# A change to a kernel

A Trainium2 kernel in Tile for eight cores. Each change is traced through the code before it is run; then its result is given, and at the end why.

## The inputs

From the reference program:

~~~python
kernel_name = 'mk_adj_resnorm_d1_adj_r2_6009de'
_drawn_inputs = setup_float32
def setup_float32(seed: int=0):
    np.random.seed(seed)
    _w = jnp.asarray
    def _rec_inputs():
        import jax
        import jax.numpy as jnp
        _gk = jax.random.key(0)
        x = -0.0005207 + 1.001 * jax.random.normal(jax.random.fold_in(_gk, 1), (3327, 128), jnp.float32)
        _a = jax.random.bernoulli(jax.random.fold_in(_gk, 2), 0.00240457, (3327, 3327))
        _a = jnp.logical_or(_a, jnp.eye(3327, dtype=bool))
        _af = _a.astype(jnp.float32)
        _af = _af * jax.random.uniform(jax.random.fold_in(_gk, 3), (3327, 3327), jnp.float32, 0.05, 1)
        adj = _af
        return (x, adj)
    x, adj = _rec_inputs()
    def _L0_gnn_setup():
        import jax, jax.numpy as jnp
        import numpy as np
        D_IN = 128
        D_ATTN = 64
        STEPS = 2
        TOP_P = 0.9
        TAU = 1.0
        LN_EPS = 1e-05
        N_NODES = 4096
        def _top_p_attention(X, W1, W2, W3):
            q = X @ W1.T @ W2.T
            k = X @ W3.T
            logits = q @ k.T / TAU
            probs = jax.nn.softmax(logits, axis=-1)
            idx = jnp.argsort(-probs, axis=-1)
            sp = jnp.take_along_axis(probs, idx, axis=-1)
            cs = jnp.cumsum(sp, axis=-1)
            keep_sorted = cs - sp < TOP_P
            rows = jnp.arange(probs.shape[0])[:, None]
            mask = jnp.zeros(probs.shape, dtype=bool).at[rows, idx].set(keep_sorted)
            A = probs * mask
            return A / jnp.maximum(A.sum(-1, keepdims=True), 1e-12)
        key = jax.random.key(0)
        ks = jax.random.split(key, 8)
        N, d, da, steps = (N_NODES, D_IN, D_ATTN, STEPS)
        X = jax.random.normal(ks[0], (N, d), dtype=jnp.float32)
        S = jax.random.uniform(ks[1], (N, N), dtype=jnp.float32)
        W1 = jax.random.normal(ks[2], (da, d), dtype=jnp.float32) / np.sqrt(d)
        W2 = jax.random.normal(ks[3], (da, da), dtype=jnp.float32) / np.sqrt(da)
        W3 = jax.random.normal(ks[4], (da, d), dtype=jnp.float32) / np.sqrt(d)
        U1 = jax.random.normal(ks[5], (steps, d, d), dtype=jnp.float32) / np.sqrt(d)
        U2 = jax.random.normal(ks[6], (steps, d, d), dtype=jnp.float32) / np.sqrt(d)
        ln_g = jnp.ones((d,), dtype=jnp.float32)
        ln_b = jnp.zeros((d,), dtype=jnp.float32)
        return {'X': X, 'S': S, 'W1': W1, 'W2': W2, 'W3': W3, 'U1': U1, 'U2': U2, 'ln_g': ln_g, 'ln_b': ln_b}
    _L0_gnn_all = _L0_gnn_setup()
    _L0_gnn_in = {k: v for k, v in _L0_gnn_all.items() if k in ('W1', 'W2', 'W3', 'U1', 'U2', 'ln_g', 'ln_b')}
    del _L0_gnn_all
    return {'x': x, 'adj': adj, 'L0_gnn_W1': _L0_gnn_in['W1'], 'L0_gnn_W2': _L0_gnn_in['W2'], 'L0_gnn_W3': _L0_gnn_in['W3'], 'L0_gnn_U1': _L0_gnn_in['U1'], 'L0_gnn_U2': _L0_gnn_in['U2'], 'L0_gnn_ln_g': _L0_gnn_in['ln_g'], 'L0_gnn_ln_b': _L0_gnn_in['ln_b']}
def setup_float32(seed=0):
    import zlib
    import numpy as np
    out = dict(_drawn_inputs(seed))
    spreads = {'L0_gnn_ln_g': (1.0, 0.2), 'L0_gnn_ln_b': (0.0, 0.1)}
    factors = {}
    for name, (base, spread) in spreads.items():
        noise = np.random.default_rng([zlib.crc32(name.encode()), seed]).standard_normal(out[name].shape)
        drawn = base * np.exp(spread * noise) if base else spread * noise
        out[name] = jnp.asarray(drawn.astype(out[name].dtype))
    for name, factor in factors.items():
        out[name] = (out[name] * factor).astype(out[name].dtype)
    return out
def setup_inputs():
    return {k: jnp.asarray(v).astype(jnp.bfloat16) for k, v in setup_float32(0).items()}
~~~

## The kernel

This version passes the check below. Parts that the changes do not touch are left out, as marked.

~~~python
from contextlib import ExitStack
import concourse.bass as bass
import concourse.tile as tile
from concourse import mybir
from concourse.masks import make_identity, make_upper_triangular
F32 = mybir.dt.float32
BF16 = mybir.dt.bfloat16
F16 = mybir.dt.float16
I32 = mybir.dt.int32
ALU = mybir.AluOpType
ACTF = mybir.ActivationFunctionType
AX = mybir.AxisListType
ENG = mybir.EngineType
N = 3327
R = 416
NP = 3328
CW = 208
BITS = 10
HBITS = 9
LOG_LO = -10.43
LOG_SPAN = 10.5
LO_VAL = 2.954e-05
SLACK = 0.0085
AUG = 256.0
HSCALE = 16384.0
LN_HSCALE = 9.704060527839234
GATHERS = ((), (0,), (1,), (), (3,), (4, 2), (), (6,), (7, 5), (), (9,), (10, 8), (11, 12))
FILL = [
    ((1, 2), (3, 4), (0,)),
    ((4, 3), (5, 6), (1, 2, 3)),
    ((5, 6), (7, 8), (4,)),
    ((7, 8), (9, 10), (5, 6)),
    ((9, 10), (11, 12), (8, 7)),
    ((12, 11), (), (9, 11, 10)),
    ((), (), (12,)),
]
DVE_MULT = (3, 8, 11)
BASES = [c * R for c in range(7)] + [N - R]
ITILES = [(384, 32), (0, 128), (128, 128), (256, 128)]
def input_shard_spec():
    return {}
def kernel(tc, ins, outs):
    nc = tc.nc
    x, adj = ins["x"], ins["adj"]
    W1, W2, W3 = ins["L0_gnn_W1"], ins["L0_gnn_W2"], ins["L0_gnn_W3"]
    U1, U2 = ins["L0_gnn_U1"], ins["L0_gnn_U2"]
    ln_g, ln_b = ins["L0_gnn_ln_g"], ins["L0_gnn_ln_b"]
    out = outs[0]
    with ExitStack() as st:
        cp = st.enter_context(tc.tile_pool(name="const", bufs=1))
        wk = st.enter_context(tc.tile_pool(name="work", bufs=5))
        sm = st.enter_context(tc.tile_pool(name="small", bufs=4))
        psA = st.enter_context(tc.tile_pool(name="psA", bufs=2, space=bass.MemoryType.PSUM))
        psH = st.enter_context(tc.tile_pool(name="psH", bufs=1, space=bass.MemoryType.PSUM))
        psB = st.enter_context(tc.tile_pool(name="psB", bufs=2, space=bass.MemoryType.PSUM))
        def ct(name, shape, dt=BF16):
            return cp.tile(shape, dt, name=name)
        def big():
            return psA.tile([128, 2, 512], F32, name="big")
        def hbig():
            return psH.tile([128, 2, 512], F32, name="hbig")
        def bank():
            return psB.tile([128, 512], F32, name="acc")
        def one(ap):
            return ap.rearrange("p (o r) -> p o r", o=1)
        why = "rank in 0..7 gives 0..2911"
        XT = ct("XT", [128, NP])
        W1s = ct("W1s", [64, 128])
        W2s = ct("W2s", [64, 64])
        W3s = ct("W3s", [64, 128])
        xo = ct("xo", [128, 4, 130])
        nc.scalar.dma_start(W3s[:], W3[:, :])
        nc.scalar.dma_start(W2s[:], W2[:, :])
        nc.scalar.dma_start(W1s[:], W1[:, :])
        nc.sync.dma_start_transpose(out=one(XT[:, 0:1248]), in_=x[0:1248, :])
        nc.sync.dma_start_transpose(out=one(XT[:, 1248:2912]), in_=x[1248:2912, :])
        nc.sync.dma_start_transpose(out=one(XT[:, 2912:NP]), in_=x[N - R:N, :])
        nc.scalar.preload_act_table_set("natural_log_exp_and_others")
        pida = nc.scalar.partition_id()
        basea = nc.s_assert_within(nc.scalar.snap(pida * R - (pida + 1) // 8), 0, N - R, skip_runtime_bounds_check_because=why)
        XO = ct("XO", [128, R])
        nc.scalar.dma_start_transpose(out=one(XO[:]), in_=x[bass.ds(basea, R), :])
        nc.scalar.dma_start(xo[:, 1:4, 0:128], x[bass.ds(basea, 384), :].rearrange("(s p) d -> p s d", p=128))
        nc.scalar.dma_start(xo[0:32, 0, 0:128], x[bass.ds(basea + 384, 32), :])
        pid = nc.sync.partition_id()
        base = nc.s_assert_within(nc.sync.snap(pid * R - (pid + 1) // 8), 0, N - R, skip_runtime_bounds_check_because=why)
        psched = ExitStack()
        psched.enter_context(tc.manual_schedule(engines={ENG.Pool}))
        kT = [ct("kT0", [128, 8, R], F16), ct("kT1", [128, 8, R], F16)]
        qT = [ct("qT0", [128, R], F16), ct("qT1", [128, R], F16)]
        kL = [ct("kL0", [128, 256], F16), ct("kL1", [128, 256], F16)]
        W3T = ct("W3T", [128, 128])
        nc.vector.memset(W3T[:, 64:128], 0.0)
        WqT = ct("WqT", [128, 128], F16)
        nc.vector.memset(WqT[:, 64:128], 0.0)
        negone = ct("negone", [128, 1], F32)
# ... lines 97 to 99 left out
        make_identity(nc, ident[:])
        kb = ct("kb", [128, 1], F32)
        nc.gpsimd.memset(kb[:], 0.0)
        nc.gpsimd.memset(kb[64:67, :], -wstep)
        nc.gpsimd.memset(kb[64:66, :], AUG)
        nc.gpsimd.memset(xo[32:64, 0, :], 0.0)
        nc.gpsimd.memset(xo[64:128, 0, :], 0.0)
        nc.gpsimd.memset(xo[:, :, 128:129], 1.0)
        nc.gpsimd.memset(xo[:, 1:4, 129:130], 0.0)
        nc.gpsimd.memset(xo[0:32, 0, 129:130], 0.0)
        identH = ct("identH", [128, 128], F16)
        nc.gpsimd.tensor_copy(identH[:], ident[:])
        identF = ct("identF", [128, 128], F32)
# ... lines 113 to 122 left out
        nc.gpsimd.memset(zz[:, 0], 1.0)
        qaug = [ct("qaug0", [128, 4, 67], F16), ct("qaug1", [128, 4, 67], F16)]
        zero1 = ct("zero1", [1, 512])
        nc.gpsimd.memset(zero1[:], 0.0)
# ... lines 127 to 130 left out
        def halves(dt=F32):
            return [psA.tile([128, 2, 512 if dt is F32 else 1024], dt, name="big") for _ in range(2)]
        def project(dst, w, src):
            pa, pb = halves()
            m = w.shape[1]
            nc.tensor.matmul(pa[0:m, 0, 0:256], w, src[:, 0:256], start=True, stop=True)
            nc.tensor.matmul(pb[0:m, 0, 0:R - 256], w, src[:, 256:R], start=True, stop=True)
            nc.vector.tensor_copy(dst[0:m, 0:256], pa[0:m, 0, 0:256])
            nc.scalar.copy(dst[0:m, 256:R], pb[0:m, 0, 0:R - 256])
        def transposed(rows, dst, evac=None):
            if evac is None:
                pa, pb = halves(BF16)
            else:
                pa = pb = psA.tile([128, 2, 1024], BF16, name="big")
            for i in (1, 2, 3, 0):
                o, m = ITILES[i]
                p, o2 = (pa, o) if pa is pb or o < 256 else (pb, o - 256)
                nc.tensor.transpose(p[:, 0, o2:o2 + m], rows(i), ident[0:m, 0:m])
            if evac is None:
                nc.vector.tensor_copy(dst[:, 0:256], pa[:, 0, 0:256])
                nc.scalar.copy(dst[:, 256:R], pb[:, 0, 0:R - 256])
            else:
                evac(dst[:, 0:R], pa[:, 0, 0:R])
        with tc.manual_schedule(engines={ENG.PE, ENG.DVE, ENG.Activation}):
            pw = psB.tile([128, 1024], BF16, name="acc")
            nc.tensor.transpose(pw[:, 64:128], W3s[:], ident[0:64, 0:64])
            nc.vector.tensor_copy(W3T[:, 0:64], pw[:, 64:128])
            pks = [big(), big(), hbig()]
            def kchunk(c):
                nc.tensor.matmul(pks[c // 2][:, c % 2, 0:R], W3T[:], XT[:, R * c:R * c + R], start=True, stop=True)
            for c in range(3):
                kchunk(c)
            nc.tensor.transpose(pw[0:64, 0:64], W2s[:], ident[0:64, 0:64])
            W2T = ct("W2T", [64, 64])
            nc.vector.tensor_copy(W2T[:], pw[0:64, 0:64])
            nc.vector.tensor_scalar(kT[0][:, 0:2, :], pks[0][:, :, 0:R], kb[:], None, op0=ALU.add)
            kchunk(3)
            pw2_ = bank()
            nc.tensor.matmul(pw2_[:, 0:64], W1s[:], W2T[:], start=True, stop=True)
            nc.scalar.copy(WqT[:, 0:64], pw2_[:, 0:64])
            nc.scalar.activation(kT[0][:, 2:4, :], pks[1][:, :, 0:R], ACTF.Identity, bias=kb[:])
            kchunk(4)
            kchunk(5)
            nc.vector.tensor_scalar(kT[0][:, 4:6, :], pks[2][:, :, 0:R], kb[:], None, op0=ALU.add)
            pq = bank()
            nc.tensor.matmul(pq[:, 0:R], WqT[:], XO[:], start=True, stop=True)
            nc.scalar.copy(qT[0][:], pq[:, 0:R])
            pks.append(big())
            kchunk(6)
            kchunk(7)
            nc.scalar.activation(kT[0][:, 6:8, :], pks[3][:, :, 0:R], ACTF.Identity, bias=kb[:])
        rT = ct("rT", [128, 25, R])
        rTl = ct("rTl", [128, 9, R])
        for c in range(8):
            b = BASES[c]
            nc.sync.dma_start_transpose(out=rT[:, 3 * c:3 * c + 3, :], in_=adj[bass.ds(base, R), b:b + 384])
            o = b + 384 - 32 * (c % 4)
            nc.sync.dma_start_transpose(out=rTl[:, c:c + 1, :], in_=adj[bass.ds(base, R), o:o + 128])
        U1T = ct("U1T", [128, 256])
        U2T = ct("U2T", [128, 256])
        nc.sync.dma_start_transpose(out=one(U1T[:]), in_=U1[:, :, :].rearrange("n a b -> (n a) b"))
        nc.sync.dma_start_transpose(out=one(U2T[:]), in_=U2[:, :, :].rearrange("n a b -> (n a) b"))
        xp = ct("xp", [128, 3, 128])
        nc.sync.dma_start(xp[:].rearrange("p s d -> p (s d)"), x[bass.ds(base, 384), :].rearrange("(p s) d -> p (s d)", s=3))
        gb = ct("gb", [128, 2, 128])
        nc.sync.dma_start(gb[:, 0, :], ln_g[:].rearrange("(o d) -> o d", o=1).broadcast_to([128, 128]))
        nc.sync.dma_start(gb[:, 1, :], ln_b[:].rearrange("(o d) -> o d", o=1).broadcast_to([128, 128]))
        iota1 = ct("iota1", [128, 2, 64], F16)
        nc.gpsimd.iota(iota1[:], pattern=[[0, 2], [1, 64]], base=1, channel_multiplier=0, allow_small_or_imprecise_dtypes=True)
        tri = ct("tri", [128, 128])
        make_upper_triangular(nc, tri[:], val=1.0, diag=False)
        onesB = ct("onesB", [128, 128])
        nc.gpsimd.memset(onesB[:], 1.0)
        onesH = ct("onesH", [64, 128], F16)
        nc.gpsimd.memset(onesH[:], 1.0)
        valid = ct("valid", [128, 4], F32)
# ... lines 207 to 217 left out
        J = ct("J", [128, 128], F16)
        nc.gpsimd.tensor_tensor(J[:, 0:64], identF[:, 0:64], identF[:, 64:128], op=ALU.add)
        nc.gpsimd.tensor_copy(J[:, 64:128], J[:, 0:64])
        nc.gpsimd.memset(qaug[0][32:64, 0, :], 0.0)
        for a in (kL[0][:], kL[1][:], kT[1][:].rearrange("p c l -> p (c l)")):
            nc.gpsimd.memset(a[64:128, :], 0.0)
            nc.gpsimd.memset(a[64:67, :], -wstep)
            nc.gpsimd.memset(a[64:66, :], AUG)
        ams = [ct(f"am{i}", [128, 2 * R], F16) for i in range(5)]
        nc.gpsimd.memset(rT[:, 24, :], 0.0)
        nc.gpsimd.memset(rTl[:, 8, :], 0.0)
# ... lines 229 to 233 left out
        nc.gpsimd.memset(payL[:, :, 129:130], 0.0)
        kTl = ct("kTl", [64, R], F16)
        XAT = [ct("XAT0", [128, 512]), ct("XAT1", [128, 512])]
        XFT = [ct("XFT0", [128, 512]), ct("XFT1", [128, 512])]
        for a in XAT + XFT:
            nc.gpsimd.memset(a[:, R:], 0.0)
        for c in range(7):
# ... lines 241 to 244 left out
        nc.gpsimd.dma_start(xg1[:, 22:24, 0:128], x[b + 128:b + 384, :].rearrange("(s p) d -> p s d", p=128))
        nc.gpsimd.dma_start(xg1[0:128, 24, 0:128], x[0:1664, :].rearrange("(c l) d -> c l d", l=R)[:, 384:416, :])
        nc.gpsimd.dma_start(xg1[0:96, 25, 0:128], x[1664:2912, :].rearrange("(c l) d -> c l d", l=R)[:, 384:416, :])
        nc.gpsimd.dma_start(xg1[96:128, 25, 0:128], x[N - 32:N, :])
        rest = [ct("rest0", [128, 8, 130]), ct("rest1", [128, 8, 130])]
        for a in rest:
            nc.gpsimd.memset(a[:], 0.0)
        for c in range(8):
            r = 32 * (c % 4)
            nc.gpsimd.tensor_copy(rest[0][r:r + 32, c, :], xg1[r:r + 32, 24 + c // 4, :])
        junkV = [ct(f"junkV{i}", [128, 128], BF16) for i in range(4)]
        junkA = ct("junkA", [128, 2, R], BF16)
        junkR = ct("junkR", [128, 4 * R], BF16)
        junkH = ct("junkH", [128, 4 * R], BF16)
        cexp = ct("cexp", [128, 4, 16, 8], F32)
        Eh = ct("Eh", [128, 4, R], F32)
        EhT = ct("EhT", [128, 26, 64], F16)
        amh = ct("amh", [128, 26, 64], F16)
        negm = ct("negm", [128, 4], F32)
        nbt = ct("nbt", [128, 4], F32)
        Tz = ct("Tz", [128, 4], F32)
        nbp = ct("nbp", [128, 4], F32)
        nbk = ct("nbk", [128, 4], F32)
        lof = ct("lof", [128, 4], F32)
        tcl = ct("tcl", [128, 4], F32)
        flag = ct("flag", [128, 4], F32)
        flagB = ct("flagB", [128, 4])
        keepf = ct("keepf", [128, 4], F32)
        rkf = ct("rkf", [128, 4], F16)
        cntI = ct("cntI", [1, 1], I32)
        brk = ct("brk", [128, 2, 4], F32)
        sc4 = ct("sc4", [128, 4, 4])
        diag = ct("diag", [128, 4, 128], F16)
        rscale = ct("rscale", [128, R], F32)
        zrow = [ct("zrow0", [1, 390]), ct("zrow1", [1, 390])]
        Pt = ct("Pt", [128, 4, 128], F16)
        PT = ct("PT", [64, 512], F16)
        nc.gpsimd.memset(PT[:, R:], 0.0)
        qhT = ct("qhT", [128, 64], F16)
        nc.gpsimd.memset(qhT[64:128, :], 0.0)
        thr = ct("thr", [128, 64], F16)
        xht = ct("xht", [128, 64])
        hrow = ct("hrow", [64, 128])
        groups = [list(range(8))]
        def slot_k(n, s, k=128):
            if s < 24:
                o = (s // 3) * R + 128 * (s % 3)
                return kT[n][:].rearrange("p c l -> p (c l)")[0:k, o:o + 128]
            return kL[n][0:k, 128 * (s - 24):128 * (s - 24) + 128]
        def logits(dst, rows, lhs, kc, c):
            last = c == 7
            nc.tensor.matmul(dst, lhs, kc, start=True, stop=not last)
            if last:
                nc.tensor.matmul(dst[:, 0:1], ones1[:, 0:rows], neg1[:], start=False, stop=True)
        def acc_tiles(zr, banks):
            accM, accL = banks
            for a in banks:
                nc.tensor.matmul(a[:, 0:260], zero1[:, 0:128], zr[:, 0:260], start=True, stop=False)
            return accM, accL, [accM[:, 0:130], accM[:, 130:260], accL[:, 0:130], accL[:, 130:260]]
        def dens(accs, floor):
            accM, accL = accs
            d = sm.tile([128, 4], F32, name="d")
            for h, a in enumerate(accs):
                nc.vector.tensor_scalar(d[:, 2 * h:2 * h + 2], a[:, 0:260].rearrange("p (t f) -> p t f", t=2)[:, :, 128], floor, None, op0=ALU.max)
            nc.vector.reciprocal(d[:], d[:])
            return d, [accM[0:32, 0:128], accM[:, 130:258], accL[:, 0:128], accL[:, 130:258]]
        def accumulate(acc, s, lhs, rhs):
            for i, (o, m) in enumerate(ITILES):
                nc.tensor.matmul(acc[i], lhs(o), rhs, start=False, stop=(s == 25 and i % 2 == 1))
        def diffuse(n, xs, rest, own):
            accM, accL, acc = acc_tiles(zrow[n], (bank(), bank()))
            for i, (o, m) in enumerate(ITILES):
                nc.tensor.matmul(acc[i], ident[0:m, :], own(i), start=False, stop=False)
            rf = rT[:].rearrange("p s l -> p (s l)")
            lf = rTl[:].rearrange("p s l -> p (s l)")
            for s in range(24):
                accumulate(acc, s, lambda o: rf[:, R * s + o:R * s + o + 128], xs(s))
            for c in range(8):
                for i, (o, m) in enumerate(ITILES):
                    nc.tensor.matmul(acc[i], lf[:, R * c + o:R * c + o + 128], rest[:, c, :], start=False, stop=(c == 7 and i % 2 == 1))
            return accM, accL
        def finishF(accs, pay, state=None, part=(0, 1, 2, 3)):
            if state is None or "dF" not in state:
                d, acc = dens(accs, 1e-30)
                if state is not None:
                    state["dF"] = (d, acc)
            else:
                d, acc = state["dF"]
            for i in part:
                m = ITILES[i][1]
                nc.scalar.activation(pay(i), acc[i], ACTF.Copy, scale=d[0:m, i:i + 1])
        def row_phase(n, xs, rest, own):
            kc, q = kT[n], qT[n]
            GA, GC = slice(0, 3), slice(3, 4)
            def mx(gs, k):
                nc.vector.tensor_reduce(out=negm[:, gs], in_=nmx[:, gs, :], op=ALU.min, axis=AX.X)
                dz = sm.tile([128, k, 4], F32, name=f"dz{k}")
                nc.vector.tensor_tensor(dz[:], negm[:, gs].unsqueeze(2).broadcast_to([128, k, 4]), nmx[:, gs, :], op=ALU.subtract)
                return dz
            def zsum(gs, k, dz):
                nc.vector.tensor_tensor(dz[:], dz[:], zz[:, gs, :], op=ALU.mult)
                zt = sm.tile([128, k], F32, name=f"zt{k}")
                nc.vector.tensor_reduce(out=zt[:], in_=dz[:], op=ALU.add, axis=AX.X)
                nc.vector.tensor_scalar(Tz[:, gs], zt[:], 0.9, None, op0=ALU.mult)
                return zt
            pis, fds = {}, {}
            bias = {2: negone}
            def setup(g0, k):
                pis[g0] = sm.tile([128, k], F32, name=f"pi{g0}")
                nc.gpsimd.tensor_scalar(pis[g0][:], negm[:, g0:g0 + k], -1.0, LOG_LO + LOG_SPAN / 2, op0=ALU.mult, op1=ALU.add)
            def aug(gs):
                nc.gpsimd.tensor_scalar(nbk[:, gs], negm[:, gs], 1.0 / wstep, -LOG_LO / wstep, op0=ALU.mult, op1=ALU.add)
                nc.gpsimd.tensor_scalar(nbp[:, gs], negm[:, gs], 1.0 / AUG, -LOG_LO / AUG, op0=ALU.mult, op1=ALU.add)
                nc.gpsimd.tensor_copy(qaug[n][:, gs, 64], nbp[:, gs])
                nc.gpsimd.tensor_tensor(qaug[n][:, gs, 65], nbp[:, gs], qaug[n][:, gs, 64], op=ALU.subtract)
            def probe(g0, k, fd=None):
                if fd is None:
                    fd = sm.tile([128, k], F32, name=f"fd{g0}")
                fds[g0] = fd
                for j in range(k):
                    t = g0 + j
                    nc.vector.scalar_tensor_tensor(
                        junkV[t][:], cand[:, t, :, :].rearrange("p c e -> p (c e)"), pis[g0][:, j:j + 1],
                        cexp[:, t, :, :].rearrange("p c e -> p (c e)"), op0=ALU.is_gt, op1=ALU.mult, accum_out=fd[:, j:j + 1])
            def step(g0, k, b):
# ... lines 370 to 372 left out
                np_ = sm.tile([128, k], F32, name=f"pi{g0}")
                if k == 1:
                    sg = sm.tile([128, 1], F32, name=f"sg{g0}")
                    nc.scalar.activation(sg[:], fds[g0][:], ACTF.Sign, bias=bias[g0][:])
                    nc.scalar.activation(np_[:], sg[:], ACTF.Identity, bias=pi[:], scale=w / 2)
                else:
                    pm = sm.tile([128, k], F32, name=f"pm{g0}")
                    nc.gpsimd.tensor_scalar(pm[:], pi[:], -(w if last else w / 2), None, op0=ALU.add)
                    bw = sm.tile([128, k], F32, name=f"bw{g0}")
# ... lines 382 to 386 left out
            with tc.manual_schedule(engines={ENG.PE, ENG.DVE, ENG.Activation}):
                pk4 = sm.tile([128, 34], F32, name="pk4")
                later = {}
                def finish(t, g, pl):
                    if t == 0:
                        nc.vector.tensor_reduce(out=pk4[:, 32:33], in_=pk4[:, 0:32], op=ALU.max, axis=AX.X, negate=True)
                        nc.scalar.activation(junkA[:], pl[:, :, 0:R], ACTF.Exp, bias=pk4[:, 32:33], scale=1.0, accum_out=pk4[:, 33:34])
                        return
                    nc.vector.tensor_reduce(out=nmx[:, t, g:g + 1], in_=cand[:, t, 4 * g:4 * g + 4, 0], op=ALU.max, axis=AX.X, negate=True)
                    nc.scalar.activation(junkA[:], pl[:, :, 0:R], ACTF.Exp, bias=nmx[:, t, g:g + 1], scale=1.0,
                                         accum_out=zz[:, t, g:g + 1])
                    if t == 1 and g == 3:
                        p3 = bank()
                        for j in range(4):
                            nc.tensor.matmul(p3[0:32, 34 * j:34 * j + 34], identF[:, 32 * j:32 * j + 32], pk4[:], start=True, stop=True)
                        p3v = p3[0:32, 0:136].rearrange("p (c e) -> p c e", c=4)
                        nc.scalar.copy(cand[0:32, 0, :, :].rearrange("p (c f) e -> p c (f e)", c=4), p3v[:, :, 0:32])
                        nc.scalar.copy(nmx[0:32, 0, :], p3v[:, :, 32])
                        nc.scalar.copy(zz[0:32, 0, :], p3v[:, :, 33])
                    elif t == 2 and g == 1:
                        pr_ = bank()
                        for i, (o, m) in enumerate(ITILES):
                            nc.tensor.matmul(pr_[0:m, 64 * i:64 * i + 64], q[0:64, o:o + m], identH[0:64, 0:64], start=True, stop=True)
                        nc.scalar.copy(qaug[n][:, 1:4, 0:64], pr_[:, 64:256].rearrange("p (t d) -> p t d", t=3))
                        nc.scalar.copy(qaug[n][0:32, 0, 0:64], pr_[0:32, 0:64])
                    elif t == 3 and g == 0:
                        later["dz"] = mx(GA, 3)
                        nc.scalar.activation(later["dz"][:], later["dz"][:], ACTF.Exp)
                        setup(0, 2)
                        setup(2, 1)
                        aug(GA)
                    elif t == 3 and g == 1:
                        zsum(GA, 3, later["dz"])
                        later["ln"] = sm.tile([128, 3], F32, name="lnT")
                        nc.scalar.activation(later["ln"][:], Tz[:, GA], ACTF.Ln)
                    elif t == 3 and g == 2:
                        nc.vector.tensor_tensor(nbt[:, GA], negm[:, GA], later["ln"][:], op=ALU.subtract)
                        for j in range(3):
                            nc.scalar.activation(cexp[:, j, :, :], cand[:, j, :, :], ACTF.Exp, bias=nbt[:, j:j + 1], scale=1.0)
# ... lines 426 to 449 left out
                for b in range(BITS):
                    if b + 1 == BITS:
                        w = LOG_SPAN / 2 ** BITS
                        fd2 = sm.tile([128, 2], F32, name="fd23")
                        pm2 = sm.tile([128, 2], F32, name="pm23")
                        bw2 = sm.tile([128, 2], F32, name="bw23")
# ... lines 456 to 470 left out
                    if b == 0:
                        zt = zsum(GC, 1, dzC)
                        bias[3] = sm.tile([128, 1], F32, name="nTz")
# ... lines 474 to 491 left out
        def ranks(pr):
            nc.tensor.matmul(pr[:, 0:4], tri[:], flagB[:], start=True, stop=False)
            for j in range(1, 4):
                nc.tensor.matmul(pr[:, j:4], onesB[:], flagB[:, 0:4 - j], start=False, stop=(j == 3))
            for j in range(4):
                nc.tensor.matmul(pr[:, 8:9], onesB[:], flagB[:, j:j + 1], start=(j == 0), stop=(j == 3))
            nc.scalar.activation(sc4[:, 0:2, :], brk[:], ACTF.Exp)
            nc.vector.tensor_copy(sc4[:, 2, :], Tz[:])
            nc.vector.scalar_tensor_tensor(rkf[:], pr[:, 0:4], 1.0, flagB[:], op0=ALU.add, op1=ALU.mult)
            nc.vector.tensor_tensor(sc4[:, 3, :], Tz[:], sc4[:, 2, :], op=ALU.subtract)
        def counts(pr):
            nc.vector.tensor_copy(cntI[:], pr[0:1, 8:9])
        class Scales:
            def __init__(self):
                self.fl = sm.tile([128, 4], F32, name="fl")
                self.es = sm.tile([128, 4], F32, name="es")
            def probes(self, ts):
                for t in ts:
                    nc.vector.scalar_tensor_tensor(
                        junkV[t][:], cand[:, t, :, :].rearrange("p c e -> p (c e)"), lof[:, t:t + 1],
                        cexp[:, t, :, :].rearrange("p c e -> p (c e)"), op0=ALU.is_gt, op1=ALU.mult, accum_out=self.fl[:, t:t + 1])
            def shift(self):
                sh = sm.tile([128, 4], F32, name="sh")
                nc.vector.tensor_tensor(sh[:], lof[:], negm[:], op=ALU.add)
                nc.vector.tensor_scalar(keepf[:], flagB[:], -1.0, HSCALE, op0=ALU.add, op1=ALU.mult)
                nc.scalar.activation(self.es[:], sh[:], ACTF.Exp)
            def total(self):
                nc.vector.tensor_tensor(self.fl[:, 0:3], self.fl[:, 0:3], Tz[:, 0:3], op=ALU.mult)
            def floor(self):
                nc.vector.tensor_scalar(self.fl[:], self.fl[:], 1e-12, -1.0, op0=ALU.max, op1=ALU.mult)
            def invert(self):
                nc.vector.reciprocal(self.fl[:], self.fl[:])
            def keep(self):
                nc.vector.tensor_tensor(self.es[:], self.es[:], keepf[:], op=ALU.mult)
            def finish(self):
                nc.vector.tensor_tensor(self.fl[:], self.fl[:], self.es[:], op=ALU.mult)
            def diagonals(self, pool):
                for t, (o, m) in enumerate(ITILES):
                    if pool:
                        nc.gpsimd.tensor_scalar(diag[:, t, :], identH[:], self.fl[:, t:t + 1], None, op0=ALU.mult)
                    else:
                        nc.scalar.activation(diag[:, t, :], identH[:], ACTF.Copy, scale=self.fl[:, t:t + 1])
            def spread(self, ps):
                for t, (o, m) in enumerate(ITILES):
                    nc.tensor.matmul(ps[:, o:o + m], onesB[0:m, :], diag[0:m, t, 0:m], start=True, stop=True)
                nc.scalar.activation(rscale[:], ps[:, 0:R], ACTF.Copy, scale=1.0 / HSCALE)
        def main_pass(n, xs, alloc_acc):
            state, tiles = {}, {}
            def front(sp, alloc=big):
                pl = alloc()
                for h in range(2):
                    nc.tensor.matmul(pl[:, h, 0:R], slot_k(n, 2 * sp + h), qT[n][:], start=True, stop=True)
                ep = wk.tile([128, 2 * R], F16, name="ep")
                nc.scalar.activation(ep[:].rearrange("p (h l) -> p h l", h=2), pl[:, :, 0:R], ACTF.Exp)
                tiles[sp] = ep
            def compare(sp):
                mk = wk.tile([128, 2 * R], F16, name="mk")
                nc.vector.tensor_scalar(mk[:], tiles[sp][:], 1.0, None, op0=ALU.is_ge)
                tiles[sp] = (tiles[sp], mk)
            def mask(sp, eng=nc.vector):
                if not isinstance(tiles[sp], tuple):
                    compare(sp)
                ep, mk = tiles[sp]
                am = ams[sp % 5]
                eng.tensor_tensor(am[:, 0:2 * R], ep[:], mk[:], op=ALU.mult)
            def gather(sp):
                if sp == 0:
                    state["acc"] = alloc_acc()
                am = ams[sp % 5]
                for h in range(2):
                    t = 2 * sp + h
                    nc.tensor.matmul(state["acc"][:, 0:R], xs(t)[:, 0:128], am[:, R * h:R * h + R], start=(t == 0), stop=(t == 25))
            return state, front, compare, mask, gather
        def hard_rows(n, xs, proj, fill, ph=None):
# ... lines 566 to 569 left out
            for t, (o, m) in enumerate(ITILES):
                nc.tensor.matmul(ph[0:66, 1, 0:64], qaug[n][0:m, t, 0:66], Pt[0:m, t, 0:64], start=(t == 0), stop=(t == 3))
            for t, (o, m) in enumerate(ITILES):
                nc.tensor.matmul(ph[:, 0, 0:4], Pt[0:m, t, :], sc4[0:m, :, t], start=(t == 0), stop=(t == 3))
            nc.vector.tensor_copy(qhT[0:66, :], ph[0:66, 1, 0:64])
            br = sm.tile([128, 2], F32, name="br")
            nc.vector.tensor_scalar(br[:], ph[:, 0, 0:2], LO_VAL, None, op0=ALU.max)
            for g in range(2):
                pe_ = big()
                for h in range(2):
                    for hh in range(2):
                        c = 4 * hh + 2 * g + h
                        logits(pe_[64 * hh:64 * hh + 64, h, 0:R], 64, qhT[:], kT[n][:, c, :], c)
                nc.scalar.activation(Eh[:, 2 * g:2 * g + 2, :], pe_[:, :, 0:R], ACTF.Exp, bias=lnh[:, 0:1])
            th = sm.tile([128, 1], F32, name="th")
            nc.vector.tensor_copy(th[:], ph[:, 0, 3:4])
            nc.vector.tensor_tensor(th[:], th[:], ph[:, 0, 2:3], op=ALU.add)
            code = sm.tile([128, 2], F32, name="code")
            nc.vector.tensor_copy(code[:], br[:].bitcast(I32))
            Wt = sm.tile([128, HBITS + 1], F32, name="Wt")
            nc.vector.tensor_tensor(Wt[:, HBITS:HBITS + 1], code[:, 1:2], code[:, 0:1], op=ALU.subtract)
            nc.vector.tensor_scalar(Wt[:, 0:HBITS], pw2[:], Wt[:, HBITS:HBITS + 1], None, op0=ALU.mult)
            pi = sm.tile([128, 1], I32, name="pih")
            nc.vector.tensor_tensor(pi[:], code[:, 0:1], Wt[:, 0:1], op=ALU.add)
            fill(-1)
            ef = Eh[:].rearrange("p c l -> p (c l)")
            for k in range(HBITS):
                fd = sm.tile([128, 1], F16, name="fdh")
                nc.vector.scalar_tensor_tensor(junkH[:], ef, pi[:].bitcast(F32), ef, op0=ALU.is_gt, op1=ALU.mult, accum_out=fd[:])
                nc.tensor.matmul(ph[:, 0, 16 + k:17 + k], J[:], fd[:], start=True, stop=True)
                pm = sm.tile([128, 1], F32, name="pmh")
                last = k + 1 == HBITS
                nc.vector.tensor_tensor(pm[:], pi[:], Wt[:, (k if last else k + 1):(k + 1 if last else k + 2)], op=ALU.subtract)
                fill(k)
                if k == 4:
                    pT = psA.tile([128, 2, 1024], F16, name="big")
                    for t, (o, m) in enumerate(ITILES):
                        nc.tensor.transpose(pT[0:64, 0, o:o + m], Pt[0:m, t, 0:64], identH[0:m, 0:m])
                    nc.scalar.copy(PT[:, 0:R], pT[0:64, 0, 0:R])
                if k in (5, 6):
                    s0, s1 = (0, 16) if k == 5 else (16, 26)
                    pe_ = big()
                    pf = pe_[:].rearrange("p a b -> p (a b)")
                    for s in range(s0, s1):
                        nc.tensor.matmul(pf[:, 64 * (s - s0):64 * (s - s0) + 64], slot_k(n, s), qhT[:], start=True, stop=True)
                    nc.scalar.activation(EhT[:, s0:s1, :], pf[:, 0:64 * (s1 - s0)].rearrange("p (s r) -> p s r", r=64), ACTF.Exp, bias=lnh[:, 1:2])
                bw = sm.tile([128, 1], F32, name="bwh")
                nc.vector.tensor_scalar(bw[:], ph[:, 0, 16 + k:17 + k], th[:], Wt[:, k:k + 1], op0=ALU.is_ge, op1=ALU.mult)
                pi = sm.tile([128, 1], I32, name="pih")
                nc.vector.tensor_tensor(pi[:], bw[:], pm[:], op=ALU.add)
            npi = sm.tile([128, 1], F32, name="npi")
            ra = sm.tile([128, 1], F32, name="ra")
            sa = sm.tile([128, 1], F32, name="sa")
            nc.scalar.activation(npi[:], pi[:].bitcast(F32), ACTF.Copy, scale=-1.0)
            nc.scalar.activation(junkR[:], ef, ACTF.Relu, bias=npi[:], accum_out=ra[:])
            nc.scalar.activation(junkR[:], ef, ACTF.Sign, bias=npi[:], accum_out=sa[:])
            dg = sm.tile([64, 64], F16, name="dg")
            nc.vector.tensor_scalar(dg[:], identF[0:64, 0:64], pi[0:64].bitcast(F32), HSCALE, op0=ALU.mult, op1=ALU.mult)
            nc.tensor.matmul(ph[:, 1, 64:128], onesH[:], dg[:], start=True, stop=True)
            nc.vector.tensor_copy(thr[:], ph[:, 1, 64:128])
            pieces = ((0, 7, nc.vector), (7, 14, nc.vector), (14, 20, nc.vector), (20, 26, nc.gpsimd))
            for s0, s1, eng in pieces[3:] + pieces[:3]:
                nc.vector.tensor_tensor(amh[:, s0:s1, :], EhT[:, s0:s1, :], thr[:].unsqueeze(1).broadcast_to([128, s1 - s0, 64]), op=ALU.is_ge)
                eng.tensor_tensor(amh[:, s0:s1, :], amh[:, s0:s1, :], EhT[:, s0:s1, :], op=ALU.mult)
            first, final = pieces[0][0], pieces[2][1] - 1
            def weighted(p):
                for s in range(pieces[p][0], pieces[p][1]):
                    nc.tensor.matmul(ph[:, 1, 128:192], xs(s)[:, 0:128], amh[:, s, :], start=(s == first), stop=(s == final))
            for p in (0, 3, 1, 2):
                weighted(p)
            ks = sm.tile([128, 1], F16, name="ks")
            nc.vector.tensor_scalar(sa[:], sa[:], 4.0 * R, 0.5, op0=ALU.add, op1=ALU.mult)
            nc.vector.scalar_tensor_tensor(ks[:], sa[:], pi[:].bitcast(F32), ra[:], op0=ALU.mult, op1=ALU.add)
            nc.vector.tensor_copy(xht[:], ph[:, 1, 128:192])
            nc.tensor.matmul(ph[:, 0, 32:33], J[:], ks[:], start=True, stop=True)
            nc.tensor.matmul(ph[0:64, 1, 192:320], xht[:], proj, start=True, stop=True)
            d = sm.tile([64, 1], F32, name="dh")
            nc.vector.tensor_scalar(d[:], ph[0:64, 0, 32:33], HSCALE, 1e-12, op0=ALU.mult, op1=ALU.max)
            nc.vector.reciprocal(d[:], d[:])
            nc.vector.tensor_scalar(hrow[:], ph[0:64, 1, 192:320], d[:], None, op0=ALU.mult)
        def perm(t, s):
            return t[:, s:s + 382:3] if s < 3 else t[:, 384:512]
        def count():
            return nc.values_load(cntI[0:1, 0:1], min_val=0, max_val=R, skip_runtime_bounds_check_because="a count of 416 flags")
        def pay(w):
            return lambda i: (payM[:, w, i - 1, 0:128] if i else payL[:, w, 0:128])
        def nothing(k=0):
            pass
        def xs1(s):
            return xg1[:, s, :]
        nc.gpsimd.tensor_copy(kL[0][0:64, :].rearrange("p (c l) -> p c l", c=8), kT[0][0:64, :, 384:416])
        facc, last_pool = row_phase(0, xs1, rest[0], lambda i: xo[0:ITILES[i][1], i, :])
        with tc.manual_schedule(engines={ENG.DVE, ENG.PE, ENG.Activation}):
            mstate, front, compare, mask, gather = main_pass(0, xs1, bank)
            sc = Scales()
            sc.shift()
            sc.probes(range(4))
            sc.total()
            front(0)
            pr = hbig()[:, 0, :]
            ranks(pr)
            sc.floor()
            counts(pr)
            sc.keep()
            sc.invert()
            front(1)
            compare(0)
            sc.finish()
            fstate = {}
            finishF(facc, pay(1), fstate, (0, 1))
            front(2, hbig)
            for sp in range(13):
                if sp < 10:
                    front(sp + 3, hbig if sp % 3 == 2 else big)
                if sp < 12:
                    compare(sp + 1)
                mask(sp, nc.gpsimd if sp in (2, 5, 8) else nc.vector)
                for t in GATHERS[sp]:
                    gather(t)
                if sp == 2:
                    finishF(facc, pay(1), fstate, (2, 3))
                elif sp == 5:
                    sc.diagonals(True)
                elif sp == 10:
                    sc.spread(bank())
            nc.vector.tensor_tensor(XAT[0][:, 0:R], mstate["acc"][:, 0:R], rscale[:], op=ALU.mult)
        cnt = count()
# ... lines 697 to 705 left out
        p = psA.tile([128, 2, 1024], BF16, name="big")
# ... lines 707 to 713 left out
        with tc.issue_after(last_pool.ins):
            with tc.collective(replica_groups=groups, shared_outs=[kT[1][0:64], gM[:], gL[:]], sems=3) as cc:
# ... lines 716 to 718 left out
                cc.remote_dma_broadcast_einops(gL[:], payL[:].rearrange("p w f -> p (w f)"), remote_sem=s2, repeat="R p f -> S p R f")
                cc.wait_inc(s0, 16, acquire=[kT[1][0:64]])
                cc.wait_inc(s1, 16, acquire=[gM[:]])
                cc.wait_inc(s2, 16, acquire=[gL[:]])
# ... lines 723 to 725 left out
        psched.close()
        nc.gpsimd.tensor_copy(kL[1][0:64, :].rearrange("p (c l) -> p c l", c=8), kT[1][0:64, :, 384:416])
        xl2 = ct("xl2", [128, 2, 130])
        for c in range(8):
# ... lines 730 to 736 left out
        def xs2(w):
            def f(s):
                if s < 24:
                    o = 390 * w + 130 * (s % 3)
                    return gM[:, s // 3, o:o + 130]
                return xl2[:, s - 24, :]
            return f
        rowsF = ct("rowsF", [128, 4, 128])
        def rF(i):
            return rowsF[0:ITILES[i][1], i, :]
        facc, _ = row_phase(1, xs2(1), rest[1], lambda i: payM[:, 1, i - 1, :] if i else payL[:, 1, :])
        sched = ExitStack()
        sched.enter_context(tc.manual_schedule(engines={ENG.DVE, ENG.PE, ENG.Activation}))
        ph = hbig()
        pr = ph[:, 0, 480:512]
        ranks(pr)
        sc = Scales()
        mstate, front, compare, mask, gather = main_pass(1, xs2(0), bank)
        zs = [None, None]
        state = {}
        def zterms(h, terms):
            for a, u in terms:
                for j in range(2):
                    s = 2 * h + j
                    lhs = (xp[:, s, :] if s < 3 else xo[:, 0, 0:128]) if a is None else perm(a, s)
                    nc.tensor.matmul(zs[h][:, 128 * j:128 * j + 128], ident[:] if a is None else lhs, lhs if a is None else u, start=False, stop=False)
        Z0 = [(None, None), (XFT[0], U1T[:, 0:128]), (XAT[0], U2T[:, 0:128]), (XFT[1], U1T[:, 128:256])]
        Z1 = [(XAT[1], U2T[:, 128:256])]
        def fill(k):
            if k == -2:
                front(0)
            elif k == -1:
                compare(0)
                mask(0, nc.gpsimd)
                counts(pr)
                sc.shift()
                sc.probes((0, 1, 2, 3))
                front(1)
                front(2)
            elif k < 7:
                masks, fronts, gathers = FILL[k]
                if k == 0:
                    sc.total()
                    sc.floor()
                    finishF(facc, rF)
                for sp in masks:
                    if sp == 1:
                        sc.invert()
                    mask(sp, nc.vector if sp in DVE_MULT else nc.gpsimd)
                    if sp == 1:
                        sc.keep()
                    elif sp == 2:
                        sc.finish()
                for i in range(max(len(fronts), len(gathers))):
                    for sp in gathers[i:i + 1]:
                        gather(sp)
                    for sp in fronts[i:i + 1]:
                        front(sp)
                if k == 0:
                    cnts.append(count())
                if k == 1:
                    sc.diagonals(False)
                elif k == 2:
                    transposed(rF, XFT[1], nc.scalar.copy)
                elif k == 3:
                    sc.spread(big()[:, 0, :])
                    transposed(pay(1), XFT[0], nc.scalar.copy)
            elif k == 7:
                nc.vector.tensor_tensor(XAT[1][:, 0:R], mstate["acc"][:, 0:R], rscale[:], op=ALU.mult)
                for h in range(2):
                    zs[h] = bank()
                    nc.tensor.matmul(zs[h][:, 0:256], zero1[:, 0:128], zero1[:, 0:256], start=True, stop=False)
                    zterms(h, Z0)
            elif k == 8:
                zterms(0, Z1)
                zterms(1, Z1)
        cnts = []
        hard_rows(1, xs2(0), U2T[:, 128:256], fill, ph)
        cnt = cnts[0]
        for s in range(4):
            nc.tensor.matmul(zs[s // 2][:, 128 * (s % 2):128 * (s % 2) + 128], perm(PT, s), hrow[:], start=False, stop=(s % 2 == 1))
        sched.close()
        with tc.If(cnt > 64):
            with tc.For_i(0, 6, 1):
                nc.vector.tensor_scalar(rkf[:], rkf[:], -64.0, None, op0=ALU.add)
                hard_rows(1, xs2(0), U2T[:, 128:256], nothing)
                for s in range(4):
                    nc.tensor.matmul(zs[s // 2][:, 128 * (s % 2):128 * (s % 2) + 128], perm(PT, s), hrow[:], start=False, stop=True, skip_group_check=True)
        tln = ct("tln", [128, 4, 128], F32)
        wln = ct("wln", [128, 4, 128], F16)
        y = ct("y", [128, 4, 128])
        def hz(i):
            return zs[i // 2][:, 128 * (i % 2):128 * (i % 2) + 128]
        def wz(i):
            return wln[:, i, :]
        def moments(src, i, mv):
            bst = sm.tile([128, 6], F32, name="bst")
            nc.vector.bn_stats(bst[:], src(i))
            return lambda: nc.vector.bn_aggr(mv[:, i, :], bst[:])
        def inverse(mv, rs, a, b):
            nc.scalar.activation(rs[:, a:b], mv[:, a:b, 1], ACTF.Ln, bias=epsT[:], scale=1.0)
            nc.scalar.activation(rs[:, a:b], rs[:, a:b], ACTF.Exp, scale=-0.5)
        def centre(i):
            nc.vector.scalar_tensor_tensor(tln[:, i, :], hz(i), mv1[:, i, 0:1], gb[:, 0, :], op0=ALU.subtract, op1=ALU.mult)
        def residual(i):
            nc.vector.scalar_tensor_tensor(wln[:, i, :], tln[:, i, :], rs1[:, i:i + 1], xb[:, i, :], op0=ALU.mult, op1=ALU.add)
        def normal(i):
            nc.vector.tensor_scalar(y[:, i, :], wln[:, i, :], mv2[:, i, 0:1], rs2[:, i:i + 1], op0=ALU.subtract, op1=ALU.mult)
        mv1, mv2 = ct("mv1", [128, 4, 2], F32), ct("mv2", [128, 4, 2], F32)
        rs1, rs2 = ct("rs1", [128, 4], F32), ct("rs2", [128, 4], F32)
        with tc.manual_schedule(engines={ENG.DVE, ENG.Activation}):
# ... lines 848 to 872 left out
            nmr = sm.tile([128, 1], F32, name="nmr")
# ... lines 874 to 890 left out
        def rows_view(c0, c1, a):
            v = out[R * c0:R * c1, :].rearrange("(c l) d -> c l d", l=R)[:, 0:384, :]
            return v.rearrange("c (p s) d -> p c (s d)", s=3)[a]
# ... lines 894 to 902 left out
~~~

## The check

Each version is built for the chip and then run in the instruction-level simulator with its race detector on. The run must end, and the outputs must be finite and agree with the reference within bounds. A version can fail by a data race, a semaphore race, a deadlock, NaN or inf, wrong values, a read of memory that it has not written, or a refusal by the build. The simulator fills memory that was never written with NaN and refuses most reads of bytes that still belong to an earlier tile. Tile gives a tile its slot at its first write; tiles of one tag take their slots in the order in which the code first writes them, while other ready work may be reordered; a deadlock over slots is found when the kernel is built.

## Change 1, to the kernel above

~~~diff
--- before.py
+++ after.py
@@ -26,15 +26,15 @@
 LN_HSCALE = 9.704060527839234
 GATHERS = ((), (0,), (1,), (), (3,), (4, 2), (), (6,), (7, 5), (), (9,), (10, 8), (11, 12))
 FILL = [
-    ((1, 2), (3, 4), (0,)),
-    ((4, 3), (5, 6), (1, 2, 3)),
-    ((5, 6), (7, 8), (4,)),
+    ((1, 2), (3, 4), ()),
+    ((3, 4), (5, 6), (0, 1, 2)),
+    ((5, 6), (7, 8), (3, 4)),
     ((7, 8), (9, 10), (5, 6)),
-    ((9, 10), (11, 12), (8, 7)),
-    ((12, 11), (), (9, 11, 10)),
+    ((9, 10), (11, 12), (7, 8)),
+    ((11, 12), (), (9,)),
+    ((), (), (10, 11)),
     ((), (), (12,)),
 ]
-DVE_MULT = (3, 8, 11)
 BASES = [c * R for c in range(7)] + [N - R]
 ITILES = [(384, 32), (0, 128), (128, 128), (256, 128)]
 def input_shard_spec():
@@ -79,7 +79,7 @@
         pida = nc.scalar.partition_id()
         basea = nc.s_assert_within(nc.scalar.snap(pida * R - (pida + 1) // 8), 0, N - R, skip_runtime_bounds_check_because=why)
         XO = ct("XO", [128, R])
-        nc.scalar.dma_start_transpose(out=one(XO[:]), in_=x[bass.ds(basea, R), :])
+        owna = nc.s_assert_within(nc.scalar.snap(pida * R), 0, NP - R, skip_runtime_bounds_check_because="rank in 0..7 gives 0..2912")
         nc.scalar.dma_start(xo[:, 1:4, 0:128], x[bass.ds(basea, 384), :].rearrange("(s p) d -> p s d", p=128))
         nc.scalar.dma_start(xo[0:32, 0, 0:128], x[bass.ds(basea + 384, 32), :])
         pid = nc.sync.partition_id()
@@ -158,23 +158,25 @@
             pks = [big(), big(), hbig()]
             def kchunk(c):
                 nc.tensor.matmul(pks[c // 2][:, c % 2, 0:R], W3T[:], XT[:, R * c:R * c + R], start=True, stop=True)
-            for c in range(3):
-                kchunk(c)
+            kchunk(0)
+            kchunk(1)
+            nc.vector.tensor_scalar(kT[0][:, 0:2, :], pks[0][:, :, 0:R], kb[:], None, op0=ALU.add)
+            kchunk(2)
             nc.tensor.transpose(pw[0:64, 0:64], W2s[:], ident[0:64, 0:64])
             W2T = ct("W2T", [64, 64])
-            nc.vector.tensor_copy(W2T[:], pw[0:64, 0:64])
-            nc.vector.tensor_scalar(kT[0][:, 0:2, :], pks[0][:, :, 0:R], kb[:], None, op0=ALU.add)
+            nc.scalar.copy(W2T[:], pw[0:64, 0:64])
             kchunk(3)
             pw2_ = bank()
             nc.tensor.matmul(pw2_[:, 0:64], W1s[:], W2T[:], start=True, stop=True)
             nc.scalar.copy(WqT[:, 0:64], pw2_[:, 0:64])
+            nc.scalar.copy(XO[:], XT[:, bass.ds(owna, R)])
             nc.scalar.activation(kT[0][:, 2:4, :], pks[1][:, :, 0:R], ACTF.Identity, bias=kb[:])
             kchunk(4)
             kchunk(5)
-            nc.vector.tensor_scalar(kT[0][:, 4:6, :], pks[2][:, :, 0:R], kb[:], None, op0=ALU.add)
             pq = bank()
             nc.tensor.matmul(pq[:, 0:R], WqT[:], XO[:], start=True, stop=True)
-            nc.scalar.copy(qT[0][:], pq[:, 0:R])
+            nc.vector.tensor_copy(qT[0][:], pq[:, 0:R])
+            nc.vector.tensor_scalar(kT[0][:, 4:6, :], pks[2][:, :, 0:R], kb[:], None, op0=ALU.add)
             pks.append(big())
             kchunk(6)
             kchunk(7)
@@ -254,7 +256,6 @@
             nc.gpsimd.tensor_copy(rest[0][r:r + 32, c, :], xg1[r:r + 32, 24 + c // 4, :])
         junkV = [ct(f"junkV{i}", [128, 128], BF16) for i in range(4)]
         junkA = ct("junkA", [128, 2, R], BF16)
-        junkR = ct("junkR", [128, 4 * R], BF16)
         junkH = ct("junkH", [128, 4 * R], BF16)
         cexp = ct("cexp", [128, 4, 16, 8], F32)
         Eh = ct("Eh", [128, 4, R], F32)
@@ -617,17 +618,11 @@
                 nc.vector.tensor_scalar(bw[:], ph[:, 0, 16 + k:17 + k], th[:], Wt[:, k:k + 1], op0=ALU.is_ge, op1=ALU.mult)
                 pi = sm.tile([128, 1], I32, name="pih")
                 nc.vector.tensor_tensor(pi[:], bw[:], pm[:], op=ALU.add)
-            npi = sm.tile([128, 1], F32, name="npi")
-            ra = sm.tile([128, 1], F32, name="ra")
-            sa = sm.tile([128, 1], F32, name="sa")
-            nc.scalar.activation(npi[:], pi[:].bitcast(F32), ACTF.Copy, scale=-1.0)
-            nc.scalar.activation(junkR[:], ef, ACTF.Relu, bias=npi[:], accum_out=ra[:])
-            nc.scalar.activation(junkR[:], ef, ACTF.Sign, bias=npi[:], accum_out=sa[:])
             dg = sm.tile([64, 64], F16, name="dg")
             nc.vector.tensor_scalar(dg[:], identF[0:64, 0:64], pi[0:64].bitcast(F32), HSCALE, op0=ALU.mult, op1=ALU.mult)
             nc.tensor.matmul(ph[:, 1, 64:128], onesH[:], dg[:], start=True, stop=True)
             nc.vector.tensor_copy(thr[:], ph[:, 1, 64:128])
-            pieces = ((0, 7, nc.vector), (7, 14, nc.vector), (14, 20, nc.vector), (20, 26, nc.gpsimd))
+            pieces = ((0, 7, nc.vector), (7, 13, nc.vector), (13, 18, nc.vector), (18, 26, nc.gpsimd))
             for s0, s1, eng in pieces[3:] + pieces[:3]:
                 nc.vector.tensor_tensor(amh[:, s0:s1, :], EhT[:, s0:s1, :], thr[:].unsqueeze(1).broadcast_to([128, s1 - s0, 64]), op=ALU.is_ge)
                 eng.tensor_tensor(amh[:, s0:s1, :], amh[:, s0:s1, :], EhT[:, s0:s1, :], op=ALU.mult)
@@ -635,16 +630,16 @@
             def weighted(p):
                 for s in range(pieces[p][0], pieces[p][1]):
                     nc.tensor.matmul(ph[:, 1, 128:192], xs(s)[:, 0:128], amh[:, s, :], start=(s == first), stop=(s == final))
+            def sums(p):
+                for s in range(pieces[p][0], pieces[p][1]):
+                    nc.tensor.matmul(ph[0:64, 0, 32:33], amh[:, s, :], xs(s)[:, 128:129], start=(s == first), stop=(s == final))
             for p in (0, 3, 1, 2):
                 weighted(p)
-            ks = sm.tile([128, 1], F16, name="ks")
-            nc.vector.tensor_scalar(sa[:], sa[:], 4.0 * R, 0.5, op0=ALU.add, op1=ALU.mult)
-            nc.vector.scalar_tensor_tensor(ks[:], sa[:], pi[:].bitcast(F32), ra[:], op0=ALU.mult, op1=ALU.add)
+                sums(p)
             nc.vector.tensor_copy(xht[:], ph[:, 1, 128:192])
-            nc.tensor.matmul(ph[:, 0, 32:33], J[:], ks[:], start=True, stop=True)
             nc.tensor.matmul(ph[0:64, 1, 192:320], xht[:], proj, start=True, stop=True)
             d = sm.tile([64, 1], F32, name="dh")
-            nc.vector.tensor_scalar(d[:], ph[0:64, 0, 32:33], HSCALE, 1e-12, op0=ALU.mult, op1=ALU.max)
+            nc.vector.tensor_scalar(d[:], ph[0:64, 0, 32:33], 1e-12, None, op0=ALU.max)
             nc.vector.reciprocal(d[:], d[:])
             nc.vector.tensor_scalar(hrow[:], ph[0:64, 1, 192:320], d[:], None, op0=ALU.mult)
         def perm(t, s):
@@ -773,35 +768,32 @@
                 sc.probes((0, 1, 2, 3))
                 front(1)
                 front(2)
-            elif k < 7:
+            elif k < 8:
                 masks, fronts, gathers = FILL[k]
-                if k == 0:
-                    sc.total()
-                    sc.floor()
-                    finishF(facc, rF)
-                for sp in masks:
-                    if sp == 1:
-                        sc.invert()
-                    mask(sp, nc.vector if sp in DVE_MULT else nc.gpsimd)
-                    if sp == 1:
-                        sc.keep()
-                    elif sp == 2:
-                        sc.finish()
+                steps = {0: (sc.total, sc.floor), 1: (sc.invert, sc.keep)}.get(k, ())
+                for i in range(2):
+                    for f in steps[i:i + 1]:
+                        f()
+                    for sp in masks[i:i + 1]:
+                        mask(sp, nc.gpsimd)
+                if k == 1:
+                    sc.finish()
                 for i in range(max(len(fronts), len(gathers))):
                     for sp in gathers[i:i + 1]:
                         gather(sp)
                     for sp in fronts[i:i + 1]:
                         front(sp)
                 if k == 0:
+                    finishF(facc, rF)
                     cnts.append(count())
-                if k == 1:
+                elif k == 2:
                     sc.diagonals(False)
-                elif k == 2:
                     transposed(rF, XFT[1], nc.scalar.copy)
                 elif k == 3:
+                    transposed(pay(1), XFT[0], nc.scalar.copy)
+                elif k == 4:
                     sc.spread(big()[:, 0, :])
-                    transposed(pay(1), XFT[0], nc.scalar.copy)
-            elif k == 7:
+            if k == 7:
                 nc.vector.tensor_tensor(XAT[1][:, 0:R], mstate["acc"][:, 0:R], rscale[:], op=ALU.mult)
                 for h in range(2):
                     zs[h] = bank()
~~~

### Trace

1. The hunks in order.
 - `FILL`: gathers regrouped, an eighth row added, `DVE_MULT` dropped. Touches `ams`, tags `ep`/`mk`/`big`, and the accumulator bank.
 - `XO`: its transpose DMA is replaced by `owna`, a scalar register value of at most 2912.
 - Projection: `kT[0][:, 0:2]` moves up, `W2T` goes to ScalarE, `XO` is copied from `XT`, `qT[0]` goes to VectorE. Touches tags `big`, `hbig`, `acc`.
 - `junkR` is dropped.
 - `hard_rows` tail: `npi`, `ra`, `sa`, `ks` are dropped; `pieces` becomes 7/6/5/8; `sums` writes `ph[0:64, 0, 32:33]`; `d` is rescaled.
 - `fill`: scale steps are woven among masks; `finishF`, `diagonals` and `spread` move; `k < 8`, then `if k == 7`.

2. Does the `XO` copy read the right columns? `XT[:, 0:2912]` holds nodes 0..2911, and `XT[:, 2912:NP]` holds `x[N - R:N]`, nodes 2911..3326. Rank 0 reads 0..415, rank 3 reads 1248..1663 and rank 7 reads 2912..3327, which are nodes 2911..3326. The old source was `basea` = pida*416 - (pida+1)//8, so 2911 for rank 7: the same nodes. The end 2912+416 = 3328 is the width of `XT`. All three transposes write `XT` before this read in code order, and Tile's tracking makes the copy wait. The offset is a multiple of 832 bytes, aligned for BF16, and only the free offset is dynamic. ScalarE may read and write SBUF, and the value was snapped on that same engine. Closed.

3. Do the projection's slots form a cycle? Tag `acc` has two slots: `pw`, then `pw2_`; `pq` needs the slot of `pw`. Its last reader is now `nc.scalar.copy(W2T[:], pw[0:64, 0:64])`, which precedes in ScalarE order. ScalarE then runs `WqT`, `XO`, and chunks 2-3. TensorE does chunk 2, the W2 transpose, chunk 3, the W1 product, chunks 4-5, then `pq`. Each wait points to something earlier in code. `pks.append(big())` reuses `pks[0]`, whose read follows chunk 1 and precedes it. VectorE's `qT[0]` copy waits for `pq`, which needs no later VectorE work. `kb` is filled by GpSimd before. No cycle.

4. Can the new `FILL` overwrite an `ams` buffer too early? Before the rounds, mask 0 writes slot 0. k=0 masks 1, 2; k=1 masks 3, 4, then gathers 0, 1, 2. k=2 masks 5 and 6 into slots 0 and 1, whose gathers 0 and 1 came at k=1; it then gathers 3, 4. k=3 masks 7 and 8 into slots 2 and 3 after gathers 2 and 3, and gathers 5, 6. k=4 masks 9 and 10 into slots 4 and 0 after 4 and 5, and gathers 7, 8. k=5 masks 11 and 12 into slots 1 and 2 after 6 and 7, and gathers 9. k=6 gathers 10, 11, and k=7 gathers 12. Each reuse follows its reader in code, so Tile can insert the wait. The order is 0..12: `start` at t=0 comes first and `stop` at t=25 last.

5. The `ep` and `mk` slots: at k=0, masks 1 and 2 precede fronts 3 and 4; at k=2, masks 5 and 6 precede fronts 7 and 8. At most three `ep` tiles are unread, against five slots. `mask` runs `compare` on VectorE, then multiplies on GpSimd; all operands are in SBUF. Good.

6. The accumulator bank: does `gather(0)` take a bank of `facc` before it is read? `finishF(facc, rF)` is at the end of k=0, and `gather(0)` is now at k=1, so the releasing reads come first in code. At k=7, `gather(12)` runs, then `XAT[1]` reads the accumulator, then `zs` takes two banks: the other old `facc` bank, and the accumulator's bank after that read. `rscale` comes from `spread` at k=4, and `diag` at k=2 after `finish` at k=1.

7. Control flow: k=7 enters `elif k < 8` with `FILL[7]`, and the table has eight rows. The separate `if k == 7` then fires. k=8 skips the first chain and reaches `elif k == 8`. The scale order is `total`, `floor`, `invert`, `keep`, `finish`, unchanged. `rowsF` is written at k=0, transposed at k=2; `XFT` is read at k=7. The extra `big` tiles are evacuated by ScalarE in code order; two slots suffice.

8. Does `sums` break PSUM accumulation? `weighted` accumulates in bank 1 of `ph`, columns 128:192; `sums` in bank 0, column 32. The Trainium skill's PSUM page says a first matmul clears written-bits over its own whole 2 KiB bank on the quadrants it writes, leaving data. The groups are therefore in different banks though interleaved. In bank 0 the columns 0:4 and 16..24 belong to closed groups, and `th` and `bw` have read them. Order (0, 3, 1, 2) gives s=0..6, 18..25, 7..12, 13..17: `first` = 0 opens and `final` = 17 closes both, covering 26 slots once.

9. Operands and scale: `amh[:, s, :]` is the stationary operand, 128 by 64, giving 64 partitions; `xs(s)[:, 128:129]` has N=1. `weighted` already pairs FP16 with BF16. `LN_HSCALE` is ln 16384, and if `lnh[:, 1]` holds it, numerator and sum both carry 16384, so removing the factor in `d` is consistent. The setting of `lnh` is left out. Both now use the same masked FP16 weights.

10. Is column 128 written, and is it one? For `xs1`, `dens` reads column 128 as the divisor, so slots 0..23 carry it; `rest[0]` copies all 130 columns of slots 24 and 25. For `xs2(0)`, slots read `gM` with w=0 and `xl2`. Earlier readers used only `[:, 0:128]` there. `payL[:, :, 129:130]` is cleared for both w, and whole payloads are broadcast, but the fill of column 128 and the `xl2` copies (lines 229 to 233, 730 to 736) are left out. The 130-wide shape of `xl2` points to a full copy; the printed lines show no contrary write.

11. Duplicate node 2911, chunk 7 row 0 (slot 21, partition 0): `EhT` is built without `neg1`, so its removal has to come from `xs`. `weighted` already needs zeros there in columns 0:128; whether column 128 is also zero for w=0 lies in left-out lines. For w=1 the diffusion divisor needs it.

12. The removed ScalarE sums fed only `ks`; printed lines show no remaining reader of them or of `junkR`. The new split of `pieces` covers 0..26 without gap, and GpSimd multiplies in SBUF.

13. Forecast: no ordering, slot or bank fault is found. The riskiest access is `xs(s)[:, 128:129]` for w=0, supported by the payload's 130-column layout though not fully printed; for the PSUM side it is closed by the separate bank of `ph[0:64, 0, 32:33]`. A pass is expected.

Verdict before the run: it passes the check (chance of passing: 83 in 100).

### Result

The version passed the check.

## Why change 1 passed

A near version deadlocked:

~~~text
concourse.bass_interp.DeadlockException: Deadlock detected!
Tile acc_2026 (needed by I-2027, InstMatmult from kernel.py::564) is waiting for a slot of tag 'acc' (without tag= or offset=, a tile's tag is its name) of pool 'psB' (bufs=2); all of that tag's slots are held by acc_1598, acc_1599.
If the tiles on a line above must be live at the same time, raise bufs= for their tag or give some of them another tag.
Core 0, ins I-2028, InstMatmult from kernel.py::564 deadlocked waiting for instruction I-2027, InstMatmult from kernel.py::564 to start in instruction I-2028
[cut]
~~~

From that version to this one:

~~~diff
--- before.py
+++ after.py
@@ -27,6 +27,6 @@
 GATHERS = ((), (0,), (1,), (), (3,), (4, 2), (), (6,), (7, 5), (), (9,), (10, 8), (11, 12))
 FILL = [
-    ((1, 2), (3, 4), (0,)),
-    ((3, 4), (5, 6), (1, 2)),
+    ((1, 2), (3, 4), ()),
+    ((3, 4), (5, 6), (0, 1, 2)),
     ((5, 6), (7, 8), (3, 4)),
     ((7, 8), (9, 10), (5, 6)),
@@ -779,6 +779,5 @@
                 if k == 1:
                     sc.finish()
-                    finishF(facc, rF)
-                for i in range(2):
+                for i in range(max(len(fronts), len(gathers))):
                     for sp in gathers[i:i + 1]:
                         gather(sp)
@@ -786,4 +785,5 @@
                         front(sp)
                 if k == 0:
+                    finishF(facc, rF)
                     cnts.append(count())
                 elif k == 2:
~~~

The place most likely to break is tag `acc` of `psB` (`bufs=2`). After the second `row_phase`, `facc` holds both slots until `finishF(facc, rF)` reads them, and the first `gather(0)` asks for a third tile through `alloc_acc`.

Here `FILL[0]` gathers nothing. `finishF` stands at the end of k=0, and `gather(0)` comes at k=1. PE therefore issues fronts 3 and 4 first, ScalarE and VectorE reach `finishF`, and a bank is freed before PE asks. The kernel before the change called `finishF` at the start of k=0, ahead of its gather.

The near version gathered 0 at k=0 and called `finishF` after `sc.finish()` at k=1. Its message has `acc_2026`, needed by I-2027, waiting while `acc_1598` and `acc_1599` hold both slots. Line 564 is the matmul in `gather`, so `acc_2026` is the gather's tile and I-2027 and I-2028 are its two matmuls; the consecutive numbers 1598 and 1599 are those of the `(bank(), bank())` pair that `diffuse` makes for `facc`. In its k=0 loop `gather(0)` precedes `front(3)` on PE. The ScalarE `Exp` of that front, and the VectorE compare of mask 3, come before `finishF` in their queues, so its reads never start.

The deciding rule, from the check's text, the code and the message: with PE, DVE and Activation under `manual_schedule`, a tile's slot is taken at its first write and the writing engine's later work stays behind that write, so the releasing reads must not depend on work queued behind it.

The trace in hindsight. Step 6 decided it: it asked whether `gather(0)` takes a bank before `facc` is read, and placed `finishF` at k=0 ahead of the gather at k=1. It did not trace the PE, ScalarE and VectorE queues that make the other order a cycle.

Step 8 has one slip: "`th` and `bw` have read them". Columns 0:2 are read by `br`; `th` reads columns 2 and 3, and `bw` reads 16..24. The conclusion stands.

Steps 9, 10 and 11 rested on left-out lines for `lnh`, column 128 at w=0 and the duplicate node. The pass shows these cause no failure of this check on these inputs; it shows nothing about the chip.

To carry over. When a change moves the first write of a pool tile or the last reads of the tiles holding its tag's slots, under a manual schedule, walk each engine's queue and check that those reads do not depend on work queued behind the waiting write.
